# A change to a kernel

A Trainium2 kernel in Tile for eight cores. Each change is traced through the code before it is run; then its result is given, and at the end why.

## The inputs

From the reference program:

~~~python
kernel_name = 'mk_vit_tower_d1_tok_img1024_r4_9f3988'
~~~

The reference program's inputs, by name, type and shape, before any split over the cores:

~~~text
x: bfloat16 [4, 512, 256, 4]
L0_tok_weight: bfloat16 [256, 4]
L0_tok_weighted_sum: bfloat16 [256, 256]
L0_attn_W_qkv: bfloat16 [256, 768]
L0_attn_b_qkv: bfloat16 [768]
L0_attn_W_proj: bfloat16 [256, 256]
L0_attn_b_proj: bfloat16 [256]
L0_ffn_Wr: bfloat16 [256, 8]
L0_ffn_br: bfloat16 [8]
L0_ffn_W1: bfloat16 [8, 256, 1024]
L0_ffn_b1: bfloat16 [8, 1024]
L0_ffn_W2: bfloat16 [8, 1024, 256]
L0_ffn_b2: bfloat16 [8, 256]
~~~

## The kernel

This version passes the check below.

~~~python
import contextlib
import numpy as np
import ml_dtypes
from concourse import mybir
import concourse.bass as bass
from concourse.kernels.custom_comms import mesh
F = mybir.dt.float32
B = mybir.dt.bfloat16
I32 = mybir.dt.int32
AF = mybir.ActivationFunctionType
OP = mybir.AluOpType
AX = mybir.AxisListType
GROUPS = [list(range(8))]
BF = ml_dtypes.bfloat16
def input_shard_spec():
    return {"x": (("core_a", "core_b"), None, None, None)}
def _slopes():
    s = np.array([2.0 ** (-0.5 * (i + 1)) for i in range(16)], np.float32)
    return s.astype(BF).astype(np.float32)
def _constants():
    sl = _slopes()
    iloc = np.arange(256, dtype=np.float32)
    qc = np.zeros((2, 128, 4, 256), np.float32)
    kc = np.zeros((128, 4, 512), np.float32)
    for h in range(16):
        t, r = h // 4, 32 * (h % 4)
        for par in range(2):
            qc[par, r + 16, t, 128:] = sl[h]
            qc[par, r + 17, t, 128:] = -iloc[128:]
            qc[par, r + 18, t, :] = par * sl[h]
            qc[par, r + 19, t, :] = -iloc * par
        kc[r + 16, t, 0:128] = iloc[:128]
        kc[r + 17, t, 0:128] = sl[h]
        kc[r + 18, t, 256:] = iloc - 256
        kc[r + 19, t, 256:] = sl[h]
    p = np.arange(128)
    tri = np.minimum(p[None, :] - p[:, None], 0).astype(np.float32)
    slopes = np.array([2.0 ** (-0.5 * (i + 1)) for i in range(16)])
    decay = np.exp(slopes[None, :, None] * np.minimum(p[:, None, None] - p[None, None, :], 0)).astype(np.float32)
    eye = np.eye(128, dtype=np.float32)
    upper = (p[:, None] < p[None, :]).astype(np.float32)
    iota1 = np.broadcast_to(np.arange(1, 257, dtype=np.float32), (128, 256))
    misc = np.concatenate([eye, tri, upper, iota1], axis=1)
    pmask = np.zeros((8, 128, 8), np.float32)
    for r in range(8):
        pmask[r, :, :r] = 1.0
    onehot = np.zeros((8, 8, 256), np.float32)
    for e in range(8):
        onehot[e, e, :] = 1.0
    return qc, kc, decay, misc, pmask, onehot
def kernel(tc, ins, outs):
    nc = tc.nc
    qc_np, kc_np, se_np, misc_np, pmask_np, oh_np = _constants()
    qc_d = nc.inline_tensor(qc_np.astype(BF), name="c_qc")
    kc_d = nc.inline_tensor(kc_np.astype(BF), name="c_kc")
    se_d = nc.inline_tensor(se_np.astype(BF), name="c_se")
    misc_d = nc.inline_tensor(misc_np.astype(BF), name="c_misc")
    pmask_d = nc.inline_tensor(pmask_np, name="c_pmask")
    oh_d = nc.inline_tensor(oh_np.astype(BF), name="c_oh")
    xin = ins["x"][:, :, :, :].rearrange("b t i d -> (b t) (i d)")
    with (
        tc.tile_pool(name="sb", bufs=1) as sb,
        tc.tile_pool(name="wk", bufs=2) as wk,
        nc.allow_non_contiguous_dma(reason="small bias vectors"),
        contextlib.ExitStack() as phase,
    ):
        pbig = phase.enter_context(tc.tile_pool(name="pbig", bufs=2, space=bass.MemoryType.PSUM))
        psm = phase.enter_context(tc.tile_pool(name="psm", bufs=2, space=bass.MemoryType.PSUM))
        pacc = phase.enter_context(tc.tile_pool(name="pacc", bufs=2, space=bass.MemoryType.PSUM))
        def big(shape, dt=F):
            return pbig.tile(shape, dt, name="big", tag="big")
        def sm(shape, dt=F):
            return psm.tile(shape, dt, name="sm", tag="sm")
        def acc(shape, dt=F):
            return pacc.tile(shape, dt, name="acc", tag="acc")
        ET = mybir.EngineType
        pid = nc.sync.partition_id()
        half = pid % 2
        identt = sb.tile([128, 128], B, name="identt")
        wsb = sb.tile([128, 2, 256], B, name="wsb")
        wsm = sb.tile([128, 2, 4], B, name="wsm")
        xs = [sb.tile([128, 2, 1024], B, name=f"x{hf}") for hf in range(2)]
        wqkv = sb.tile([128, 2, 768], B, name="wqkv")
        qc = sb.tile([128, 4, 256], B, name="qc")
        kc = sb.tile([128, 4, 512], B, name="kc")
        decay = sb.tile([128, 16, 128], B, name="decay")
        misc = sb.tile([128, 640], B, name="misc")
        bv = sb.tile([128, 2], B, name="bv")
        wproj = sb.tile([128, 2, 256], B, name="wproj")
        bproj = sb.tile([1, 256], B, name="bproj")
        bpc = sb.tile([128, 2], B, name="bpc")
        br = sb.tile([128, 8], B, name="br")
        wr = sb.tile([128, 2, 8], B, name="wr")
        pmask = sb.tile([128, 8], F, name="pmask")
        b1p = sb.tile([128, 1024], B, name="b1p")
        b2p = sb.tile([128, 256], B, name="b2p")
        ohp = sb.tile([128, 8, 256], B, name="ohp")
        w1 = [sb.tile([128, 2, 1024], B, name=f"w1_{e}") for e in range(8)]
        w2 = [sb.tile([128, 8, 256], B, name=f"w2_{e}") for e in range(8)]
        bqkv = ins["L0_attn_b_qkv"]
        junk = sb.tile([128, 512], B, name="junk")
        brow = sb.tile([1, 2, 16, 32], B, name="brow")
        quarter = sb.tile([1, 2], B, name="quarter")
        nc.vector.memset(junk[:], 0.0)
        nc.vector.memset(brow[:], 0.0)
        nc.vector.memset(quarter[:, 0:1], 0.25)
        nc.vector.memset(quarter[:, 1:2], 1.0)
        wqk = sb.tile([128, 2, 2, 16, 32], B, name="wqk")
        nc.gpsimd.memset(wqk[:], 0.0)
        with tc.manual_schedule(engines={ET.SP}):
            nc.scalar.dma_start(out=identt[:], in_=misc_d[:, 0:128])
            nc.scalar.dma_start(out=wsb[:], in_=ins["L0_tok_weighted_sum"][:, :].rearrange("(b p) i -> p b i", p=128))
            nc.scalar.dma_start(out=wsm[:], in_=ins["L0_tok_weight"][:, :].rearrange("(b p) d -> p b d", p=128))
            for t in range(2):
                nc.sync.dma_start(out=xs[0][:, t, :], in_=xin[bass.ds(half * 256 + t * 128, 128), :])
            nc.sync.dma_start(out=xs[1][:], in_=xin[bass.ds((1 - half) * 256, 256), :].rearrange("(t p) f -> p t f", p=128))
            nc.scalar.dma_start(out=wqkv[:], in_=ins["L0_attn_W_qkv"][:, :].rearrange("(b p) f -> p b f", p=128))
            nc.sync.dma_start(out=qc[:], in_=qc_d[bass.ds(half, 1), :, :, :].rearrange("o p t q -> p (o t) q"))
            nc.scalar.dma_start(out=brow[:, :, :, 0:16], in_=bqkv[0:512].rearrange("(o w h d) -> o w h d", o=1, w=2, d=16))
            nc.sync.dma_start(out=kc[:], in_=kc_d[:, :, :])
            nc.sync.dma_start(out=bv[:], in_=bqkv[512:768].rearrange("(b p) -> p b", p=128))
            nc.sync.dma_start(out=decay[:], in_=se_d[:, :, :])
            nc.sync.dma_start(out=misc[:, 128:640], in_=misc_d[:, 128:640])
            nc.sync.dma_start(out=wproj[:], in_=ins["L0_attn_W_proj"][:, :].rearrange("(b p) f -> p b f", p=128))
            nc.sync.dma_start(out=bproj[:], in_=ins["L0_attn_b_proj"][:].rearrange("(o c) -> o c", o=1))
            nc.sync.dma_start(out=bpc[:], in_=ins["L0_attn_b_proj"][:].rearrange("(b p) -> p b", p=128))
            nc.sync.dma_start(out=br[:], in_=ins["L0_ffn_br"][:].partition_broadcast(128))
            nc.sync.dma_start(out=wr[:], in_=ins["L0_ffn_Wr"][:, :].rearrange("(b p) e -> p b e", p=128))
            nc.sync.dma_start(out=pmask[:], in_=pmask_d[bass.ds(pid, 1), :, :].rearrange("o p r -> (o p) r"))
            for e in range(8):
                nc.sync.dma_start(out=w1[e][:], in_=ins["L0_ffn_W1"][e, :, :].rearrange("(k p) h -> p k h", p=128))
                nc.sync.dma_start(out=w2[e][:], in_=ins["L0_ffn_W2"][e, :, :].rearrange("(k p) h -> p k h", p=128))
        ident = identt[:]
        upper = misc[:, 256:384]
        iota1 = misc[:, 384:640]
        dg = sb.tile([128, 2, 4, 128], B, name="dg")
        wsmf = sb.tile([128, 2, 4], F, name="wsmf")
        wt_hi = sb.tile([128, 2, 4, 256], B, name="wt_hi")
        wt_lo = sb.tile([128, 2, 4, 256], B, name="wt_lo")
        va = sb.tile([128, 4, 16, 17], B, name="va")
        mhalf = sb.tile([128, 2], F, name="mhalf")
        bqkf = sb.tile([128, 2, 4], F, name="bqkf")
        hnT = sb.tile([128, 2, 512], B, name="hnT")
        hres = sb.tile([128, 2, 256], F, name="hres")
        qa = sb.tile([128, 4, 256], B, name="qa")
        ka = sb.tile([128, 4, 512], B, name="ka")
        wflat = wqk[:].rearrange("p c w h d -> p c w (h d)")
        wbb = sb.tile([128, 2, 128], B, name="wbb")
        oT = sb.tile([128, 2, 768], B, name="oT")
        SW = sb.tile([128, 2, 768], B, name="SW")
        ones = sb.tile([128, 128], B, name="ones")
        avg = sb.tile([128, 128], B, name="avg")
        wrc = sb.tile([128, 2, 8], F, name="wrc")
        wrs = sb.tile([128, 2, 2, 8], B, name="wrs")
        wpT = sb.tile([128, 2, 256], B, name="wpT")
        wpr = sb.tile([128, 2, 8], F, name="wpr")
        wprs = sb.tile([128, 2, 2, 8], B, name="wprs")
        wts_ = sb.tile([128, 2, 2, 4, 8], B, name="wts_")
        wtr = sb.tile([128, 2, 4, 8], F, name="wtr")
        wtrs = sb.tile([128, 2, 2, 4, 8], B, name="wtrs")
        lres = sb.tile([128, 2, 8], F, name="lres")
        def token_weights(ib, ob, ps):
            nc.tensor.matmul(ps, wsb[:, ob, ib * 128:(ib + 1) * 128], dg[:, ob], start=True, stop=True)
            return wt_hi[:, ib, :, ob * 128:(ob + 1) * 128], wt_lo[:, ib, :, ob * 128:(ob + 1) * 128]
        xT = {}
        def turn_x(hf, t, copy):
            xp = (sm if hf == 0 else acc)([128, 8, 128], B)
            for ib in range(2):
                for d in range(4):
                    src = xs[hf][:, t, :].rearrange("p (b i d) -> p b i d", b=2, d=4)[:, ib, :, d]
                    nc.tensor.transpose(xp[:, ib * 4 + d, :], src, ident)
            xT[hf, t] = sb.tile([128, 8, 128], B, name=f"xT{hf}{t}")
            copy(xT[hf, t][:], xp[:])
        hps, hns = {}, {}
        stat = {}
        def tokens(hf, t, pool):
            hp = pool([128, 256])
            hps[hf, t] = hp
            for c in range(8):
                nc.tensor.matmul(hp[:], xT[hf, t][:, c, :], wt_hi[:, c // 4, c % 4, :], start=(c == 0), stop=(c == 7), skip_group_check=True)
        def moments(hf, t):
            hp = hps[hf, t]
            st = wk.tile([128, 6], F, name="st")
            mv = wk.tile([128, 2], F, name="mv")
            rstd = wk.tile([128, 1], F, name="rstd")
            nc.vector.bn_stats(st[:], hp[:])
            nc.vector.bn_aggr(mv[:], st[:])
            nc.vector.tensor_scalar(rstd[:], mv[:, 1:2], 1e-5, None, op0=OP.add)
            nc.gpsimd.tensor_tensor(rstd[:], rstd[:], mhalf[:, 0:1], op=OP.pow)
            stat[hf, t] = mv, rstd
        def normal(hf, t):
            hp, (mv, rstd) = hps[hf, t], stat[hf, t]
            hn = wk.tile([128, 256], B, name="hn")
            nc.vector.tensor_scalar(hn[:], hp[:], mv[:, 0:1], rstd[:], op0=OP.subtract, op1=OP.mult)
            hns[hf, t] = hn
        def turn_h(hf, t):
            tp = (big if hf == 0 else sm)([128, 2, 128], B)
            for cb in range(2):
                nc.tensor.transpose(tp[:, cb, :], hns[hf, t][:, cb * 128:(cb + 1) * 128], ident)
            c0 = hf * 256 + t * 128
            nc.vector.tensor_copy(hnT[:, :, c0:c0 + 128], tp[:])
        def queries(t, pool=sm):
            ps = pool([128, 256])
            for cb in range(2):
                nc.tensor.matmul(ps[:], wflat[:, cb, 0, t * 128:(t + 1) * 128], hnT[:, cb, 0:256], start=(cb == 0), stop=(cb == 1))
            nc.vector.scalar_tensor_tensor(qa[:, t, :], ps[:], bqkf[:, 0, t:t + 1], qc[:, t, :], op0=OP.add, op1=OP.add)
        def keys(hf, t, pool=sm):
            ps = pool([128, 256])
            cs = slice(hf * 256, hf * 256 + 256)
            for cb in range(2):
                nc.tensor.matmul(ps[:], wflat[:, cb, 1, t * 128:(t + 1) * 128], hnT[:, cb, cs], start=(cb == 0), stop=(cb == 1))
            nc.vector.scalar_tensor_tensor(ka[:, t, cs], ps[:], bqkf[:, 1, t:t + 1], kc[:, t, cs], op0=OP.add, op1=OP.add)
        def values(hf):
            ps = sm([128, 2, 256])
            for t in range(2):
                for cb in range(2):
                    c0 = hf * 256 + t * 128
                    nc.tensor.matmul(ps[:, t, :], hnT[:, cb, c0:c0 + 128], wqkv[:, cb, 512:768], start=(cb == 0), stop=(cb == 1))
            nc.scalar.copy(va[:, hf * 2:hf * 2 + 2, :, 0:16], ps[:].rearrange("p t (h d) -> p t h d", d=16))
        pv = []
        pts = {}
        def router_weights():
            ps = sm([128, 8])
            for cb in range(2):
                nc.tensor.matmul(ps[:], avg[:], wr[:, cb, :], start=(cb == 0), stop=(cb == 1))
            for cb in range(2):
                nc.vector.tensor_tensor(wrc[:, cb, :], wr[:, cb, :], ps[:], op=OP.subtract)
            nc.vector.tensor_copy(wrs[:, :, 0, :], wrc[:])
            nc.vector.tensor_tensor(wrs[:, :, 1, :], wrc[:], wrs[:, :, 0, :], op=OP.subtract)
            tp = sm([128, 2, 256], B)
            for a in range(2):
                for b in range(2):
                    nc.tensor.transpose(tp[:, b, a * 128:(a + 1) * 128], wproj[:, a, b * 128:(b + 1) * 128], ident)
            nc.vector.tensor_copy(wpT[:], tp[:])
        def router_fold():
            ps = sm([128, 2, 8])
            for a in range(2):
                for b in range(2):
                    for i in range(2):
                        nc.tensor.matmul(ps[:, a, :], wpT[:, b, a * 128:(a + 1) * 128], wrs[:, b, i, :], start=(b == 0 and i == 0), stop=(b == 1 and i == 1))
            nc.vector.tensor_copy(wpr[:], ps[:])
            nc.vector.tensor_copy(wprs[:, :, 0, :], wpr[:])
            nc.vector.tensor_tensor(wprs[:, :, 1, :], wpr[:], wprs[:, :, 0, :], op=OP.subtract)
        def residual(t):
            hp = hps[0, t]
            for c in range(8):
                nc.tensor.matmul(hp[:], xT[0, t][:, c, :], wt_lo[:, c // 4, c % 4, :], start=False, stop=False, skip_group_check=True)
            for cb in range(2):
                nc.tensor.matmul(hp[:], bv[:, cb:cb + 1].to_broadcast([128, 128]), wproj[:, cb, :], start=False, stop=False, skip_group_check=True)
            nc.tensor.matmul(hp[:], ones[0:1, :], bproj[:], start=False, stop=True, skip_group_check=True)
            nc.scalar.copy(hres[:, t, :], hp[:])
        def residual_fold():
            wt = wk.tile([128, 2, 4, 8], F, name="wt")
            nc.vector.tensor_tensor(wt[:], wsm[:].unsqueeze(3).to_broadcast([128, 2, 4, 8]), wrc[:].unsqueeze(2).to_broadcast([128, 2, 4, 8]), op=OP.mult)
            nc.vector.tensor_copy(wts_[:, :, 0], wt[:])
            nc.vector.tensor_tensor(wts_[:, :, 1], wt[:], wts_[:, :, 0], op=OP.subtract)
            ps = sm([128, 2, 4, 8])
            for ib in range(2):
                for ob in range(2):
                    for i in range(2):
                        nc.tensor.matmul(ps[:, ib], wsb[:, ob, ib * 128:(ib + 1) * 128], wts_[:, ob, i], start=(ob == 0 and i == 0), stop=(ob == 1 and i == 1))
            nc.vector.tensor_copy(wtr[:], ps[:])
            nc.vector.tensor_copy(wtrs[:, 0], wtr[:])
            nc.vector.tensor_tensor(wtrs[:, 1], wtr[:], wtrs[:, 0], op=OP.subtract)
        def residual_logits():
            ps = sm([128, 2, 8])
            for q in range(2):
                for c in range(8):
                    for i in range(2):
                        nc.tensor.matmul(ps[:, q, :], xT[0, q][:, c, :], wtrs[:, i, c // 4, c % 4, :], start=(c == 0 and i == 0), stop=False)
                for i in range(2):
                    for cb in range(2):
                        nc.tensor.matmul(ps[:, q, :], bv[:, cb:cb + 1].to_broadcast([128, 128]), wprs[:, cb, i, :], start=False, stop=False)
                        nc.tensor.matmul(ps[:, q, :], bpc[:, cb:cb + 1].to_broadcast([128, 128]), wrs[:, cb, i, :], start=False, stop=(i == 1 and cb == 1))
            nc.vector.tensor_copy(lres[:], ps[:])
        def scores(hf, pair):
            t, g = pair // 2, (pair % 2) * 2
            pt = sb.tile([128, 2, 2, 256], B, name=f"pt{hf}{pair}", tag="pt", bufs=6)
            ps = big([128, 2, 2, 256])
            for k in range(2):
                for a in range(2):
                    r = 32 * (g + a)
                    nc.tensor.matmul(ps[:, a, k, :], ka[r:r + 32, t, (hf * 2 + k) * 128:(hf * 2 + k + 1) * 128], qa[r:r + 32, t, :], start=True, stop=True, tile_position=(r, 0))
            nc.scalar.activation(pt[:], ps[:], AF.Exp)
            pts[hf, pair] = pt
        def fade(pair):
                pt = pts[0, pair]
                dgl = pt[:].rearrange("p a k (s q) -> p a (k s) q", q=128)[:, :, 0::3, :]
                nc.gpsimd.tensor_tensor(dgl, dgl, decay[:, pair * 2:pair * 2 + 2, :].unsqueeze(2).to_broadcast([128, 2, 2, 128]), op=OP.mult)
        def weighted(hf, pair):
            pt = pts[hf, pair]
            for a in range(2):
                h = pair * 2 + a
                for q in range(2):
                    for k in range(2):
                        if len(pv) < 2:
                            pv.append(acc([128, 16, 17]))
                        nc.tensor.matmul(pv[q][:, h, :], pt[:, a, k, q * 128:(q + 1) * 128], va[:, hf * 2 + k, h, :], start=(hf == 0 and h == 0 and k == 0), stop=(hf == 1 and k == 1), skip_group_check=True)
        with tc.manual_schedule(engines={ET.PE, ET.DVE, ET.Activation, ET.Pool}):
            wu = big([128, 512])
            for i in range(9):
                nc.tensor.matmul(wu[:], junk[:, 0:128], junk[:], start=True, stop=True)
            nc.gpsimd.memset(mhalf[:], -0.5)
            nc.vector.tensor_copy(wsmf[:], wsm[:])
            for ob in range(2):
                for d in range(4):
                    if ob == 1 and d >= 2:
                        nc.gpsimd.tensor_scalar(dg[:, ob, d, :], ident, wsmf[:, ob, d:d + 1], 0.0, op0=OP.mult, op1=OP.add)
                    else:
                        nc.vector.tensor_scalar(dg[:, ob, d, :], ident, wsmf[:, ob, d:d + 1], None, op0=OP.mult)
            lows = []
            for ob in range(2):
                for ib in range(2):
                    ps = (big, acc)[ob]([128, 512])
                    hi, lo = token_weights(ib, ob, ps[:])
                    if ib == 0:
                        nc.scalar.copy(hi, ps[:])
                    else:
                        nc.vector.tensor_copy(hi, ps[:])
                    lows.append((lo, ps, hi))
            turn_x(0, 0, nc.vector.tensor_copy)
            turn_x(0, 1, nc.scalar.copy)
            for lo, ps, hi in lows[2:]:
                nc.vector.tensor_tensor(lo, ps[:], hi, op=OP.subtract)
            nc.gpsimd.memset(va[:, :, :, 16:17], 1.0)
            for cb in range(2):
                nc.gpsimd.tensor_scalar(wqk[:, cb, 0, :, 0:16], wqkv[:, cb, 0:256].rearrange("p (h d) -> p h d", d=16), 0.25, 0.0, op0=OP.mult, op1=OP.add)
                nc.gpsimd.tensor_copy(wqk[:, cb, 1, :, 0:16], wqkv[:, cb, 256:512].rearrange("p (h d) -> p h d", d=16))
            nc.gpsimd.memset(ones[:], 1.0)
            tokens(0, 0, sm)
            moments(0, 0)
            bp = acc([128, 2, 4])
            for w_ in range(2):
                for t in range(4):
                    nc.tensor.matmul(bp[:, w_, t:t + 1], brow[:, w_, t * 4:(t + 1) * 4, :], quarter[:, w_:w_ + 1], start=True, stop=True)
            nc.scalar.copy(bqkf[:], bp[:])
            tokens(0, 1, sm)
            turn_x(1, 0, nc.scalar.copy)
            turn_x(1, 1, nc.scalar.copy)
            moments(0, 1)
            normal(0, 0)
            nc.vector.tensor_tensor(lows[0][0], lows[0][1][:], lows[0][2], op=OP.subtract)
            normal(0, 1)
            nc.vector.tensor_tensor(lows[1][0], lows[1][1][:], lows[1][2], op=OP.subtract)
            nc.gpsimd.memset(avg[:], 1.0 / 256.0)
            nc.gpsimd.memset(wbb[:], 0.0)
            nc.gpsimd.memset(oT[:], 0.0)
            nc.gpsimd.memset(SW[:], 0.0)
            nc.gpsimd.memset(b1p[:], 0.0)
            nc.gpsimd.memset(b2p[:], 0.0)
            nc.gpsimd.memset(ohp[:], 0.0)
            nc.sync.dma_start(out=b1p[0:8, :], in_=ins["L0_ffn_b1"][:, :])
            nc.sync.dma_start(out=b2p[0:8, :], in_=ins["L0_ffn_b2"][:, :])
            nc.sync.dma_start(out=ohp[0:8, :, :], in_=oh_d[:, :, :])
            turn_h(0, 0)
            tokens(1, 0, acc)
            turn_h(0, 1)
            queries(0, big)
            keys(0, 0, big)
            scores(0, 0)
            moments(1, 0)
            scores(0, 1)
            residual(0)
            residual(1)
            queries(1)
            keys(0, 1)
            tokens(1, 1, acc)
            values(0)
            normal(1, 0)
            moments(1, 1)
            queries(2)
            keys(0, 2)
            scores(0, 2)
            normal(1, 1)
            fade(0)
            turn_h(1, 0)
            scores(0, 3)
            fade(1)
            queries(3)
            keys(0, 3)
            turn_h(1, 1)
            weighted(0, 0)
            scores(0, 4)
            fade(2)
            keys(1, 0)
            weighted(0, 1)
            scores(0, 5)
            fade(3)
            values(1)
            weighted(0, 2)
            scores(0, 6)
            fade(4)
            keys(1, 1)
            weighted(0, 3)
            scores(0, 7)
            fade(5)
            keys(1, 2)
            weighted(0, 4)
            scores(1, 0)
            fade(6)
            keys(1, 3)
            weighted(0, 5)
            scores(1, 1)
            fade(7)
            weighted(0, 6)
            scores(1, 2)
            weighted(1, 0)
            router_weights()
            scores(1, 3)
            weighted(0, 7)
            weighted(1, 1)
            scores(1, 4)
            weighted(1, 2)
            router_fold()
            scores(1, 5)
            weighted(1, 3)
            residual_fold()
            scores(1, 6)
            weighted(1, 4)
            residual_logits()
            scores(1, 7)
            weighted(1, 5)
            weighted(1, 6)
            weighted(1, 7)
        h2 = sb.tile([128, 2, 256], F, name="h2")
        xnb = sb.tile([128, 2, 256], B, name="xnb")
        st2 = sb.tile([128, 2, 6], F, name="st2")
        mv2 = sb.tile([128, 2, 2], F, name="mv2")
        rstd2 = sb.tile([128, 2], F, name="rstd2")
        lg = sb.tile([128, 2, 8], F, name="lg")
        lgc = sb.tile([128, 2, 8], F, name="lgc")
        rs = sb.tile([128, 2, 16], F, name="rs")
        y = sb.tile([128, 2, 256], B, name="y")
        yT = [sb.tile([128, 2, 128], B, name=f"yT{q}") for q in range(2)]
        nmean = sb.tile([128, 2], F, name="nmean")
        nbias = sb.tile([128, 2], F, name="nbias")
        okm = sb.tile([128, 32], F, name="okm")
        okc = sb.tile([128, 1], F, name="okc")
        okb = sb.tile([128, 1], B, name="okb")
        bad = sb.tile([1, 4], I32, name="bad")
        pp = [None, None]
        def project(check):
            for q in range(2):
                nc.vector.reciprocal(rs[:, q, :], pv[q][:, :, 16])
                nc.vector.tensor_tensor(y[:, q, :].rearrange("p (h d) -> p h d", d=16), pv[q][:, :, 0:16], rs[:, q, :].unsqueeze(2).to_broadcast([128, 16, 16]), op=OP.mult)
            if check:
                nc.vector.tensor_scalar(okm[:], rs[:].rearrange("p q h -> p (q h)"), 1e-15, None, op0=OP.is_ge)
                nc.vector.scalar_tensor_tensor(okm[:], rs[:].rearrange("p q h -> p (q h)"), 1e15, okm[:], op0=OP.is_le, op1=OP.mult, accum_out=okc[:])
                nc.vector.tensor_copy(okb[:], okc[:])
            for q in range(2):
                tp = big([128, 2, 128], B)
                for cb in range(2):
                    nc.tensor.transpose(tp[:, cb, :], y[:, q, cb * 128:(cb + 1) * 128], ident)
                if q == 0:
                    nc.scalar.copy(yT[q][:], tp[:])
                else:
                    nc.vector.tensor_copy(yT[q][:], tp[:])
            if check:
                nc.tensor.matmul(okp, ones[:], okb[:], start=True, stop=True)
                nc.vector.tensor_scalar(bad[:, 0:1], lp[0:1, 2, 0:1], 4095.5, None, op0=OP.is_lt)
            for q in range(2):
                for cb in range(2):
                    nc.tensor.matmul(pp[q], yT[q][:, cb, :], wproj[:, cb, :], start=(cb == 0), stop=(cb == 1))
            for q in range(2):
                for cb in range(2):
                    for i in range(2):
                        nc.tensor.matmul(lp[:, q, :], yT[q][:, cb, :], wprs[:, cb, i, :], start=(cb == 0 and i == 0), stop=(cb == 1 and i == 1))
            for q in range(2):
                nc.vector.tensor_tensor(h2[:, q, :], pp[q], hres[:, q, :], op=OP.add)
                nc.vector.bn_stats(st2[:, q, :], h2[:, q, :])
            for q in range(2):
                nc.vector.bn_aggr(mv2[:, q, :], st2[:, q, :])
            nc.vector.tensor_scalar(rstd2[:], mv2[:, :, 1], 1e-5, None, op0=OP.add)
            nc.vector.tensor_tensor(lgc[:], lp[:, 0:2, :], lres[:], op=OP.add)
            nc.vector.tensor_scalar(nmean[:], mv2[:, :, 0], -1.0, None, op0=OP.mult)
            nc.gpsimd.tensor_tensor(rstd2[:], rstd2[:], mhalf[:, 0:2], op=OP.pow)
        def spin(n, pool=big):
            wu = pool([128, 512])
            for i in range(n):
                nc.tensor.matmul(wu[:, 0:128], junk[:, 0:128], junk[:, 0:128], start=True, stop=True)
        def exact_attention():
            tri = sb.tile([128, 4, 128], F, name="tri", tag="ptf", bufs=1)
            for hh in range(4):
                nc.vector.tensor_scalar(tri[:, hh, :], misc[:, 128:256], 2.0 ** (-0.5 * (hh + 1)), None, op0=OP.mult)
            qt = sb.tile([128, 256], B, name="qt", tag="pt", bufs=6)
            kt = sb.tile([128, 512], B, name="kt", tag="pt", bufs=6)
            with tc.For_i(0, 4, 1) as t:
                nc.vector.tensor_copy(qt[:], qa[:, bass.ds(t, 1), :].rearrange("p o q -> p (o q)"))
                nc.vector.tensor_copy(kt[:], ka[:, bass.ds(t, 1), :].rearrange("p o k -> p (o k)"))
                for hh in range(4):
                    r = 32 * hh
                    for q in range(2):
                        ps = big([128, 512])
                        nc.tensor.matmul(ps[:], qt[r:r + 32, q * 128:(q + 1) * 128], kt[r:r + 32, :], start=True, stop=True, tile_position=(r, 0))
                        dia = ps[:, q * 128:(q + 1) * 128]
                        nc.vector.tensor_tensor(dia, dia, tri[:, hh, :], op=OP.add)
                        mx = wk.tile([128, 1], F, name="mx")
                        nc.vector.reduce_max(mx[:], ps[:], axis=AX.X)
                        nc.vector.tensor_scalar(mx[:], mx[:], -1.0, None, op0=OP.mult)
                        pe = sb.tile([128, 512], B, name="pe", tag="pt", bufs=6)
                        nc.scalar.activation(pe[:], ps[:], AF.Exp, bias=mx[:])
                        tp = big([128, 4, 128], B)
                        for k in range(4):
                            nc.tensor.transpose(tp[:, k, :], pe[:, k * 128:(k + 1) * 128], ident)
                        pq = sb.tile([128, 4, 128], B, name="pq", tag="pt", bufs=6)
                        nc.vector.tensor_copy(pq[:], tp[:])
                        for k in range(4):
                            nc.tensor.matmul(pv[q][:, bass.ds(t * 4 + hh, 1), :], pq[:, k, :], va[:, k, bass.ds(t * 4 + hh, 1), :], start=(k == 0), stop=(k == 3))
                nc.vector.tensor_scalar(tri[:], tri[:], 0.25, None, op0=OP.mult)
        with tc.manual_schedule(engines={ET.PE, ET.DVE, ET.Activation, ET.Pool}):
            lp = acc0 = sm([128, 3, 8])
            ps = sm([128, 2, 256])
            pp = [ps[:, 0, :], ps[:, 1, :]]
            okp = lp[:, 2, 0:1]
            project(True)
            spin(8)
        flag = nc.values_load(bad[0:1, 0:1], min_val=0, max_val=1, skip_runtime_bounds_check_because="a comparison gives 0 or 1")
        with tc.If(flag > 0):
            exact_attention()
            project(False)
        top = sb.tile([128, 2, 8], F, name="top")
        ntop = sb.tile([128, 2], F, name="ntop")
        ex = sb.tile([128, 2, 8], F, name="ex")
        sel = sb.tile([128, 2, 8], B, name="sel")
        wts = sb.tile([128, 2, 8], F, name="wts")
        wsum = sb.tile([128, 2], F, name="wsum")
        rank1 = sb.tile([128, 2, 8], F, name="rank1")
        cnt = sb.tile([128, 8], F, name="cnt")
        cnti = sb.tile([1, 8], I32, name="cnti")
        offi = sb.tile([1, 8], I32, name="offi")
        scan = sb.tile([1, 8], F, name="scan")
        zero8 = sb.tile([1, 8], F, name="zero8")
        nc.gpsimd.memset(zero8[:], 0.0)
        warm = sb.tile([1, 1], F, name="warm")
        with tc.manual_schedule(engines={ET.PE, ET.DVE, ET.Activation}):
            nc.vector.tensor_tensor(nbias[:], nmean[:], rstd2[:], op=OP.mult)
            nc.scalar.activation(xnb[:, 0, :], h2[:, 0, :], AF.Identity, bias=nbias[:, 0:1], scale=rstd2[:, 0:1])
            for q in range(2):
                nc.vector.scalar_tensor_tensor(lg[:, q, :], lgc[:, q, :], rstd2[:, q:q + 1], br[:], op0=OP.mult, op1=OP.add)
            for q in range(2):
                nc.vector.max(top[:, q, :], lg[:, q, :])
            for q in range(2):
                nc.vector.tensor_scalar(sel[:, q, :], lg[:, q, :], top[:, q, 1:2], None, op0=OP.is_ge)
            spin(16)
            rk = sm([128, 3, 8])
            nc.tensor.matmul(rk[:, 2, :], ones[:], sel[:, 0, :], start=True, stop=False)
            nc.tensor.matmul(rk[:, 2, :], ones[:], sel[:, 1, :], start=False, stop=True)
            nc.tensor.matmul(rk[:, 0, :], upper, sel[:, 0, :], start=True, stop=True)
            nc.tensor.matmul(rk[:, 1, :], ones[:], sel[:, 0, :], start=True, stop=False)
            nc.tensor.matmul(rk[:, 1, :], upper, sel[:, 1, :], start=False, stop=True)
            spin(8)
            nc.vector.tensor_scalar(ntop[:], top[:, :, 0], -1.0, None, op0=OP.mult)
            nc.vector.tensor_scalar(xnb[:, 1, :], h2[:, 1, :], mv2[:, 1, 0:1], rstd2[:, 1:2], op0=OP.subtract, op1=OP.mult)
            for q in range(2):
                nc.scalar.activation(ex[:, q, :], lg[:, q, :], AF.Exp, bias=ntop[:, q:q + 1])
            nc.scalar.activation(warm[:], ex[0:1, 1, 0:1], AF.Gelu)
            nc.vector.tensor_scalar(cnti[:], rk[0:1, 2, :], 1.0, None, op0=OP.max)
            nc.vector.tensor_copy(cnt[:], rk[:, 2, :])
            nc.vector.scalar_tensor_tensor(rank1[:], rk[:, 0:2, :], 1.0, sel[:], op0=OP.add, op1=OP.mult)
        cnt_all = sb.tile([128, 8, 8], F, name="cnt_all")
        mesh.tile_mesh_allgather_device(tc, cnt_all[:], cnt[:], "R p f -> S p R f", replica_groups=GROUPS)
        phase.close()
        pm = phase.enter_context(tc.tile_pool(name="pm", bufs=1, space=bass.MemoryType.PSUM, reuse_waits="tile"))
        pn = [nc.tensor.shape_register(e) for e in range(8)]
        an = [nc.scalar.shape_register(e) for e in range(8)]
        dn = [nc.vector.shape_register(e) for e in range(8)]
        vals = {}
        def load_counts(et):
            _, vals[et] = nc.values_load_multi_w_load_instructions(cnti[0:1, :], engines=[et], min_val=1, max_val=256, skip_runtime_bounds_check_because="counts of 256 tokens, raised to at least 1")
        def set_shapes(eng, regs, et, e0, step):
            v = vals[et][e0 % 8:e0 % 8 + 4]
            eng.move_shape(regs[e0:e0 + 4], [[(1, n), (step, 2)] if step else [(1, n)] for n in v])
        def offsets():
            yield nc.vector.tensor_tensor_scan(scan[:], cnt[0:1, :], zero8[:], 0.0, op0=OP.add, op1=OP.add)
            yield nc.vector.tensor_tensor(scan[:], scan[:], cnt[0:1, :], op=OP.subtract)
            yield nc.vector.tensor_scalar(offi[:], scan[:], 512.0, None, op0=OP.min)
        offs = {}
        def load_offsets(et):
            _, offs[et] = nc.values_load_multi_w_load_instructions(offi[0:1, :], engines=[et], min_val=0, max_val=512, skip_runtime_bounds_check_because="lowered to at most 512")
        wb = sb.tile([128, 2, 128], F, name="wb")
        S = sb.tile([128, 8, 2, 256], B, name="S")
        ST = sb.tile([128, 8, 128], B, name="ST")
        osb = sb.tile([128, 4, 256], B, name="osb")
        ots = [sb.tile([128, 2, 256], B, name=f"ots{i}") for i in range(2)]
        for i in range(2):
            nc.gpsimd.memset(ots[i][:], 0.0)
        xgs = [sb.tile([128, 2, 256], B, name=f"xgs{i}") for i in range(2)]
        gT = [sb.tile([128, 8, 256], B, name=f"gT{i}") for i in range(2)]
        def select(e):
            for t in range(2):
                nc.vector.tensor_scalar(S[:, e, t, :], iota1, rank1[:, t, e:e + 1], None, op0=OP.is_equal)
        def weigh(e, eng, et):
            for t in range(2):
                if eng is nc.gpsimd:
                    eng.tensor_scalar(SW[:, t, bass.ds(offs[et][e], 256)], S[:, e, t, :], wb[:, t, e:e + 1], 0.0, op0=OP.mult, op1=OP.add)
                else:
                    eng.tensor_scalar(SW[:, t, bass.ds(offs[et][e], 256)], S[:, e, t, :], wb[:, t, e:e + 1], None, op0=OP.mult)
        tmp = sb.tile([128, 8, 8], F, name="tmp")
        base = sb.tile([128, 8], F, name="base")
        gr = sb.tile([128, 2, 8], F, name="gr")
        def gates():
            for q in range(2):
                yield nc.vector.scalar_tensor_tensor(wts[:, q, :], ex[:, q, :], 1.0, sel[:, q, :], op0=OP.mult, op1=OP.mult, accum_out=wsum[:, q:q + 1])
            yield nc.vector.reciprocal(wsum[:], wsum[:])
            yield nc.vector.tensor_tensor(wts[:], wts[:], wsum[:].unsqueeze(2).to_broadcast([128, 2, 8]), op=OP.mult)
        def keep():
            yield nc.vector.tensor_tensor(tmp[:], cnt_all[:].rearrange("p r e -> p e r"), pmask[:].unsqueeze(1).to_broadcast([128, 8, 8]), op=OP.mult)
            yield nc.vector.reduce_sum(base[:], tmp[:], axis=AX.X)
            yield nc.vector.tensor_tensor(gr[:], rank1[:], base[:].unsqueeze(1).to_broadcast([128, 2, 8]), op=OP.add)
            yield nc.vector.scalar_tensor_tensor(wb[:, :, 0:8], gr[:], 512.0, wts[:], op0=OP.is_le, op1=OP.mult)
        fin = pm.tile([128, 2, 256], F, name="fin")
        state = {}
        def gather(e):
            xg = pm.tile([128, 2, 256], F, name="xg", tag="xg", bufs=1)
            for cb in range(2):
                for t in range(2):
                    nc.tensor.matmul(xg[:, cb, :].shape_from_register(pn[e]), xnb[:, t, cb * 128:(cb + 1) * 128], S[:, e, t, :].shape_from_register(pn[e]), start=(t == 0), stop=(t == 1))
            nc.vector.tensor_copy(xgs[e % 2][:].shape_from_register(dn[e]), xg[:].shape_from_register(dn[e]))
        def first(e):
            for u in range(4):
                hp = pm.tile([128, 2, 256], F, name="hp", tag="hp", bufs=4)
                for k in range(2):
                    hb = u * 2 + k
                    o = hp[:, k, :].shape_from_register(pn[e])
                    nc.tensor.matmul(o, b1p[:, hb * 128:(hb + 1) * 128], ohp[:, e, :].shape_from_register(pn[e]), start=True, stop=False)
                    for cb in range(2):
                        nc.tensor.matmul(o, w1[e][:, cb, hb * 128:(hb + 1) * 128], xgs[e % 2][:, cb, :].shape_from_register(pn[e]), start=False, stop=(cb == 1))
                nc.scalar.activation(gT[e % 2][:, u * 2:(u + 1) * 2, :].shape_from_register(an[e]), hp[:].shape_from_register(an[e]), AF.Gelu)
        def second(e):
            op_ = pm.tile([128, 2, 256], F, name="op", tag="op", bufs=2)
            for cb in range(2):
                for hb in range(8):
                    nc.tensor.matmul(op_[:, cb, :].shape_from_register(pn[e]), w2[e][:, hb, cb * 128:(cb + 1) * 128], gT[e % 2][:, hb, :].shape_from_register(pn[e]), start=(hb == 0), stop=(hb == 7))
            nc.vector.tensor_copy(ots[e % 2][:].shape_from_register(dn[e]), op_[:].shape_from_register(dn[e]))
        def place(e):
            nc.vector.tensor_copy(oT[:, :, bass.ds(offs[ET.DVE][e], 256)], ots[e % 2][:])
        wTp = sb.tile([128, 2, 128], B, name="wTp")
        with tc.manual_schedule(engines={ET.PE, ET.DVE, ET.Activation, ET.Pool}):
            load_counts(ET.PE)
            set_shapes(nc.tensor, pn, ET.PE, 0, 0)
            load_counts(ET.Activation)
            set_shapes(nc.scalar, an, ET.Activation, 0, 256)
            set_shapes(nc.scalar, an, ET.Activation, 4, 256)
            off_, gate_, keep_ = offsets(), gates(), keep()
            select(0)
            load_counts(ET.DVE)
            set_shapes(nc.vector, dn, ET.DVE, 0, 256)
            next(off_)
            select(1)
            gather(0)
            next(off_)
            first(0)
            set_shapes(nc.tensor, pn, ET.PE, 4, 0)
            next(gate_)
            next(off_)
            gather(1)
            next(gate_)
            set_shapes(nc.vector, dn, ET.DVE, 4, 256)
            load_offsets(ET.DVE)
            load_offsets(ET.Pool)
            select(2)
            next(gate_)
            gather(2)
            select(3)
            next(gate_)
            for i in range(1, 9):
                if i < 8:
                    first(i)
                if i < 6:
                    gather(i + 2)
                if i == 1:
                    next(keep_)
                if 1 <= i < 5:
                    select(i + 3)
                if i == 1:
                    next(keep_)
                second(i - 1)
                if i == 1:
                    next(keep_)
                place(i - 1)
                if i == 1:
                    next(keep_)
                    nc.gpsimd.tensor_copy(wbb[:, :, 0:8], wb[:, :, 0:8])
                    for e in range(4):
                        weigh(e, nc.gpsimd, ET.Pool)
                if i == 5:
                    weigh(4, nc.vector, ET.DVE)
                if i == 6:
                    weigh(5, nc.vector, ET.DVE)
                    weigh(6, nc.vector, ET.DVE)
                if i == 7:
                    weigh(7, nc.vector, ET.DVE)
                if i == 6:
                    tp = pm.tile([128, 2, 128], B, name="xg", tag="xg", bufs=1)
                    for t in range(2):
                        nc.tensor.transpose(tp[:, t, :], wbb[:, t, :], ident)
                    nc.scalar.copy(wTp[:], tp[:])
                if i == 7:
                    for t in range(2):
                        nc.tensor.matmul(fin[:, t, :], wTp[:, t, :], b2p[:], start=(t == 0), stop=False, skip_group_check=True)
            for h in range(2):
                sp = pm.tile([128, 4, 128], B, name="xg", tag="xg", bufs=1)
                for j in range(4):
                    b = h * 2 + j // 2
                    nc.tensor.transpose(sp[:, j, :], SW[:, j % 2, b * 128:(b + 1) * 128], ident)
                nc.scalar.copy(ST[:, h * 4:(h + 1) * 4, :], sp[:])
            for b in range(4):
                tr = pm.tile([128, 256], F, name="hp", tag="hp", bufs=4)
                for cb in range(2):
                    nc.tensor.matmul(tr[:, cb * 128:(cb + 1) * 128], oT[:, cb, b * 128:(b + 1) * 128], ident, start=True, stop=True)
                if b % 2:
                    nc.scalar.copy(osb[:, b, :], tr[:])
                else:
                    nc.vector.tensor_copy(osb[:, b, :], tr[:])
            for b in range(4):
                for t in range(2):
                    nc.tensor.matmul(fin[:, t, :], ST[:, b * 2 + t, :], osb[:, b, :], start=False, stop=(b == 3), skip_group_check=True)
        res = sb.tile([128, 2, 256], B, name="res")
        nc.vector.tensor_tensor(res[:], fin[:], h2[:], op=OP.add)
        every = sb.tile([128, 8, 512], B, name="every")
        mesh.tile_mesh_allgather_device(tc, every[:], res[:].rearrange("p t c -> p (t c)"), "R p f -> S p R f", replica_groups=GROUPS)
        nc.sync.dma_start(
            out=outs[0][:, :, :].rearrange("b t c -> (b t) c").rearrange("(r t p) c -> p (r t) c", t=2, p=128),
            in_=every[:].rearrange("p r (t c) -> p (r t) c", t=2),
        )
~~~

## The check

Each version is built for the chip and then run in the instruction-level simulator with its race detector on. The run must end, and the outputs must be finite and agree with the reference within bounds. A version can fail by a data race, a semaphore race, a deadlock, NaN or inf, wrong values, a read of memory that it has not written, or a refusal by the build. The simulator fills memory that was never written with NaN and refuses most reads of bytes that still belong to an earlier tile. Tile gives a tile its slot at its first write; tiles of one tag take their slots in the order in which the code first writes them, while other ready work may be reordered; a deadlock over slots is found when the kernel is built. The race detector takes semaphore waits and drains, with what follows from them, as order. Queue order serves between TensorE's matmuls and transposes, except in the row-tile case below; on another engine it does not order a compute instruction's write after an earlier compute instruction's read, whatever the distance. It also counts as data races, when nothing orders them, two engines on one PSUM bank and 32-partition quadrant, reads included; two matmuls from different row tiles of one tiling mode into one bank and quadrant; and two Pool instructions in which different Q7 cores both read or both write the same 16 partitions, the cores being counted from each operand's start partition. A wait on an engine's compute instruction covers its earlier compute instructions. Most reads of SBUF or PSUM bytes last written under another tensor's name are refused, padding included.

## Change 1, to the kernel above

~~~diff
--- before.py
+++ after.py
@@ -262,17 +262,16 @@
             nc.vector.tensor_copy(wtr[:], ps[:])
             nc.vector.tensor_copy(wtrs[:, 0], wtr[:])
             nc.vector.tensor_tensor(wtrs[:, 1], wtr[:], wtrs[:, 0], op=OP.subtract)
-        def residual_logits():
-            ps = sm([128, 2, 8])
-            for q in range(2):
-                for c in range(8):
-                    for i in range(2):
-                        nc.tensor.matmul(ps[:, q, :], xT[0, q][:, c, :], wtrs[:, i, c // 4, c % 4, :], start=(c == 0 and i == 0), stop=False)
+        def residual_logits(q):
+            ps = sm([128, 8])
+            for c in range(8):
                 for i in range(2):
-                    for cb in range(2):
-                        nc.tensor.matmul(ps[:, q, :], bv[:, cb:cb + 1].to_broadcast([128, 128]), wprs[:, cb, i, :], start=False, stop=False)
-                        nc.tensor.matmul(ps[:, q, :], bpc[:, cb:cb + 1].to_broadcast([128, 128]), wrs[:, cb, i, :], start=False, stop=(i == 1 and cb == 1))
-            nc.vector.tensor_copy(lres[:], ps[:])
+                    nc.tensor.matmul(ps[:], xT[0, q][:, c, :], wtrs[:, i, c // 4, c % 4, :], start=(c == 0 and i == 0), stop=False)
+            for i in range(2):
+                for cb in range(2):
+                    nc.tensor.matmul(ps[:], bv[:, cb:cb + 1].to_broadcast([128, 128]), wprs[:, cb, i, :], start=False, stop=False)
+                    nc.tensor.matmul(ps[:], bpc[:, cb:cb + 1].to_broadcast([128, 128]), wrs[:, cb, i, :], start=False, stop=(i == 1 and cb == 1))
+            nc.vector.tensor_copy(lres[:, q, :], ps[:])
         def scores(hf, pair):
             t, g = pair // 2, (pair % 2) * 2
             pt = sb.tile([128, 2, 2, 256], B, name=f"pt{hf}{pair}", tag="pt", bufs=6)
@@ -396,6 +395,7 @@
             fade(5)
             keys(1, 2)
             weighted(0, 4)
+            router_weights()
             scores(1, 0)
             fade(6)
             keys(1, 3)
@@ -403,21 +403,21 @@
             scores(1, 1)
             fade(7)
             weighted(0, 6)
+            router_fold()
             scores(1, 2)
             weighted(1, 0)
-            router_weights()
+            residual_fold()
             scores(1, 3)
             weighted(0, 7)
             weighted(1, 1)
             scores(1, 4)
             weighted(1, 2)
-            router_fold()
+            residual_logits(0)
             scores(1, 5)
             weighted(1, 3)
-            residual_fold()
+            residual_logits(1)
             scores(1, 6)
             weighted(1, 4)
-            residual_logits()
             scores(1, 7)
             weighted(1, 5)
             weighted(1, 6)
@@ -541,14 +541,14 @@
                 nc.vector.max(top[:, q, :], lg[:, q, :])
             for q in range(2):
                 nc.vector.tensor_scalar(sel[:, q, :], lg[:, q, :], top[:, q, 1:2], None, op0=OP.is_ge)
-            spin(16)
+            spin(10)
             rk = sm([128, 3, 8])
             nc.tensor.matmul(rk[:, 2, :], ones[:], sel[:, 0, :], start=True, stop=False)
             nc.tensor.matmul(rk[:, 2, :], ones[:], sel[:, 1, :], start=False, stop=True)
             nc.tensor.matmul(rk[:, 0, :], upper, sel[:, 0, :], start=True, stop=True)
             nc.tensor.matmul(rk[:, 1, :], ones[:], sel[:, 0, :], start=True, stop=False)
             nc.tensor.matmul(rk[:, 1, :], upper, sel[:, 1, :], start=False, stop=True)
-            spin(8)
+            spin(6)
             nc.vector.tensor_scalar(ntop[:], top[:, :, 0], -1.0, None, op0=OP.mult)
             nc.vector.tensor_scalar(xnb[:, 1, :], h2[:, 1, :], mv2[:, 1, 0:1], rstd2[:, 1:2], op0=OP.subtract, op1=OP.mult)
             for q in range(2):
@@ -645,24 +645,25 @@
             select(0)
             load_counts(ET.DVE)
             set_shapes(nc.vector, dn, ET.DVE, 0, 256)
+            gather(0)
+            select(1)
+            set_shapes(nc.tensor, pn, ET.PE, 4, 0)
             next(off_)
-            select(1)
-            gather(0)
-            next(off_)
+            next(gate_)
             first(0)
-            set_shapes(nc.tensor, pn, ET.PE, 4, 0)
-            next(gate_)
+            select(2)
             next(off_)
             gather(1)
             next(gate_)
+            next(off_)
+            next(gate_)
+            select(3)
+            gather(2)
+            next(gate_)
+            load_offsets(ET.Pool)
             set_shapes(nc.vector, dn, ET.DVE, 4, 256)
             load_offsets(ET.DVE)
-            load_offsets(ET.Pool)
-            select(2)
-            next(gate_)
-            gather(2)
-            select(3)
-            next(gate_)
+            next(keep_)
             for i in range(1, 9):
                 if i < 8:
                     first(i)
@@ -674,22 +675,18 @@
                     select(i + 3)
                 if i == 1:
                     next(keep_)
-                second(i - 1)
-                if i == 1:
-                    next(keep_)
-                place(i - 1)
+                if i == 8:
+                    sp = pm.tile([128, 8, 128], B, name="xg", tag="xg", bufs=1)
+                    for j in range(8):
+                        nc.tensor.transpose(sp[:, j, :], SW[:, j % 2, (j // 2) * 128:(j // 2 + 1) * 128], ident)
+                    nc.vector.tensor_copy(ST[:], sp[:])
                 if i == 1:
                     next(keep_)
                     nc.gpsimd.tensor_copy(wbb[:, :, 0:8], wb[:, :, 0:8])
-                    for e in range(4):
+                    for e in range(8):
                         weigh(e, nc.gpsimd, ET.Pool)
-                if i == 5:
-                    weigh(4, nc.vector, ET.DVE)
-                if i == 6:
-                    weigh(5, nc.vector, ET.DVE)
-                    weigh(6, nc.vector, ET.DVE)
-                if i == 7:
-                    weigh(7, nc.vector, ET.DVE)
+                second(i - 1)
+                place(i - 1)
                 if i == 6:
                     tp = pm.tile([128, 2, 128], B, name="xg", tag="xg", bufs=1)
                     for t in range(2):
@@ -699,24 +696,16 @@
                     for t in range(2):
                         nc.tensor.matmul(fin[:, t, :], wTp[:, t, :], b2p[:], start=(t == 0), stop=False, skip_group_check=True)
             for h in range(2):
-                sp = pm.tile([128, 4, 128], B, name="xg", tag="xg", bufs=1)
+                tr = pm.tile([128, 2, 256], B, name="hp", tag="hp", bufs=4)
                 for j in range(4):
                     b = h * 2 + j // 2
-                    nc.tensor.transpose(sp[:, j, :], SW[:, j % 2, b * 128:(b + 1) * 128], ident)
-                nc.scalar.copy(ST[:, h * 4:(h + 1) * 4, :], sp[:])
-            for b in range(4):
-                tr = pm.tile([128, 256], F, name="hp", tag="hp", bufs=4)
-                for cb in range(2):
-                    nc.tensor.matmul(tr[:, cb * 128:(cb + 1) * 128], oT[:, cb, b * 128:(b + 1) * 128], ident, start=True, stop=True)
-                if b % 2:
-                    nc.scalar.copy(osb[:, b, :], tr[:])
-                else:
-                    nc.vector.tensor_copy(osb[:, b, :], tr[:])
-            for b in range(4):
-                for t in range(2):
+                    nc.tensor.transpose(tr[:, j // 2, (j % 2) * 128:(j % 2 + 1) * 128], oT[:, j % 2, b * 128:(b + 1) * 128], ident)
+                (nc.vector.tensor_copy, nc.scalar.copy)[h](osb[:, h * 2:h * 2 + 2, :], tr[:])
+            res = sb.tile([128, 2, 256], B, name="res")
+            for t in range(2):
+                for b in range(4):
                     nc.tensor.matmul(fin[:, t, :], ST[:, b * 2 + t, :], osb[:, b, :], start=False, stop=(b == 3), skip_group_check=True)
-        res = sb.tile([128, 2, 256], B, name="res")
-        nc.vector.tensor_tensor(res[:], fin[:], h2[:], op=OP.add)
+                nc.vector.tensor_tensor(res[:, t, :], fin[:, t, :], h2[:, t, :], op=OP.add)
         every = sb.tile([128, 8, 512], B, name="every")
         mesh.tile_mesh_allgather_device(tc, every[:], res[:].rearrange("p t c -> p (t c)"), "R p f -> S p R f", replica_groups=GROUPS)
         nc.sync.dma_start(
~~~

### Trace

1. Hunks in order, facts only.
 - `residual_logits(q)`: one `sm` tile `[128, 8]` per q in place of one `[128, 2, 8]`; writes `lres[:, q, :]`.
 - Schedule: `router_weights`, `router_fold` and `residual_fold` move earlier; `residual_logits(0)` and `(1)` stand before `scores(1, 5)` and `scores(1, 6)`.
 - `spin(16)` becomes `spin(10)`, `spin(8)` becomes `spin(6)`; tag `big`.
 - Expert prologue: reorders `gather`, `select`, `next(off_)`, `next(gate_)`, `set_shapes`, `load_offsets`; one `next(keep_)` now precedes the loop.
 - Loop: the `SW` transposes move to i == 8 as one `[128, 8, 128]` bf16 `xg` tile; all eight `weigh` calls go to Pool at i == 1; `second` and `place` follow them.
 - Tail: `oT` is turned by transposes into two bf16 `hp` tiles; the fin loops swap; `res` is added per t.

2. Are the residual logits complete? For each q, the only start is at c == 0, i == 0; 16 matmuls accumulate, then 8 more, with stop at i == 1, cb == 1. The group covers columns 0:8 alone in its bank, so no second group clears its bits. `lres[:, 0, :]` and `lres[:, 1, :]` are both written before `nc.vector.tensor_tensor(lgc[:], lp[:, 0:2, :], lres[:], ...)`. Closed.

3. Do the moved router helpers read unwritten bytes? `router_weights` reads `avg` (memset before `turn_h(0, 0)`), `wr` and `wproj` (loaded at the top). `router_fold` reads `wpT` and `wrs`, written by `router_weights` before `scores(1, 0)`. `residual_fold` reads `wrc`, `wsm` and `wsb`, and writes `wtrs`. `residual_logits(0)` comes after both folds, so `wtrs` and `wprs` exist. `sm` has two slots, and each tile is evacuated by DVE inside its own helper. Closed. The spin counts only alter how many matmuls write a junk `big` tile.

4. Do the generators have enough steps, in the right order? `offsets` has three yields; `next(off_)` is now met three times, all before `load_offsets(ET.Pool)`, so `offi` is written when loaded. `gates` has four yields (two, then the reciprocal, then the product); four `next(gate_)` calls stand before the loop. `keep` has four yields: one before the loop, one early in trip i == 1, one after `select(4)`, one in the block just before `weigh`. The fourth writes `wb[:, :, 0:8]`, directly before `nc.gpsimd.tensor_copy(wbb[:, :, 0:8], wb[:, :, 0:8])`. Closed.

5. Are shape registers set before use? `gather(0)` uses `pn[0]` and `dn[0]`, set by the calls for e0 = 0 above it. `pn[4:8]` are set before `first(0)`, `dn[4:8]` before the loop, and `an[0:8]` at the start. `gather(4)` first occurs at i == 2. Closed. `gather(0)`, `(1)` and `(2)` also follow `select(0)`, `select(1)` and `select(2)`.

6. Which `S` planes exist when the eight `weigh` calls are reached? The producer is `nc.vector.tensor_scalar(S[:, e, t, :], iota1, rank1[:, t, e:e + 1], ...)` in `select(e)`. The consumer is `eng.tensor_scalar(SW[...], S[:, e, t, :], wb[:, t, e:e + 1], 0.0, ...)`.
 Before the loop: `select(0)`, `select(1)`, `select(2)`, `select(3)`.
 Trip i == 1: `first(1)`, `gather(3)`, a keep step, `select(4)` from `select(i + 3)`, a keep step, then the last keep step and `for e in range(8): weigh(e, nc.gpsimd, ET.Pool)`.
 So planes 0 to 4 are written. `weigh(5)`, `weigh(6)` and `weigh(7)` are traced while planes 5, 6 and 7 have no writer.
 Their writers come in trips i == 2, 3 and 4: `select(5)`, `select(6)`, `select(7)`. The line `if 1 <= i < 5:` is unchanged.

7. Could another line fill those planes? `S = sb.tile([128, 8, 2, 256], B, name="S")` has no memset; the `memset` calls nearby cover `ots`, and earlier ones cover `oT` and `SW`. Only `select` writes `S`.
 Could scheduling move the selects ahead of the weighs? Dependencies follow the traced order, so `select(5)` is a write after the Pool read in `weigh(5)` and must wait for it; DVE and Pool are also in `manual_schedule`. The dependency preserves the wrong order instead of repairing it.
 Thus this is not an unordered pair: `weigh(5)` reads 128 partitions by 256 bf16 values per t that were never written. The tag `S` has one tile in the `sb` pool, open all through, so no earlier tile's data stands there under its name. In the simulator such bytes are NaN; multiplied by `wb` they remain NaN and would go into `SW`. The old code had `weigh(5)` at i == 6, after `select(5)` at i == 2, so only the move breaks it. Every core meets it, whatever the token counts.

8. Does the DVE wait on Pool close a cycle? `weigh` needs `wb`, `offs[ET.Pool]` and `S`, all of earlier DVE work or of nothing; `select(5)` waits for the Pool read, and Pool waits for no later DVE instruction. No cycle appears.

9. Remaining PSUM places. `sp` is 8 × 128 × 2 = 2048 bytes, one bank; its `xg` slot was last used by `tp` at i == 6, copied to `wTp` by ScalarE. Banks: fin 1, xg 1, hp 4, op 2, total 8. `tr` is bf16 like `oT`, so the transpose output keeps its input's dtype; it fills 1024 bytes, in unit-step runs of 128. The Trainium skill says such a transpose writes two 2-byte slots as one word, which even, aligned runs satisfy. Index `b * 2 + t` in `ST` matches `j`, with b = j // 2 and t = j % 2.

10. Does the DVE add on `fin[:, 0, :]` collide with PE writing `fin[:, 1, :]` in the same bank? Both are in one tensor, whose same-bank accesses by two engines are serialised, so the t == 1 matmuls wait for the add. The start flag stays on t == 0 at i == 7, so t == 1 overwrites cleared bits and later adds. Closed, apart from time lost.

11. Weighing. The only fault found is step 6: `weigh(5)` to `weigh(7)` read planes of `S` before any `select` writes them, certain on every schedule. The immediate failure is the read of never-written memory; the NaN in `SW` and the output would be its consequence, so a report of NaN is the next likeliest form. A race is unlikely since the later selects are ordered after the reads.

Verdict before the run: it reads memory that it has not written, or goes out of bounds (chance of passing: 3 in 100).

### Result

The version read memory that it had not written, or went out of bounds.

~~~text
concourse.bass_interp.WorkerFailure: Worker process crashed during simulation: 1 (exit code 1), 2 (exit code 1), 3 (exit code 1), 4 (exit code 1), 5 (exit code 1), 7 (exit code 1)
Worker 1 raised RuntimeError: Attempt to read data for sbuf tensor S_1201 (id: 167) accessed memory that's uninitialized
(The other workers' errors are in this exception's `raised`, and on stderr.)
~~~

## Trying a fix

Step 6 found this fault: the message's `S_1201` is tile `S`, whose planes 5 to 7 `range(8)` makes Pool weigh in trip 1. A repair must put each `weigh(e)` after `select(e)`; keeping those three on Pool in trips 2 to 4 preserves the change's intent.

~~~diff
--- before.py
+++ after.py
@@ -684,6 +684,8 @@
                     next(keep_)
                     nc.gpsimd.tensor_copy(wbb[:, :, 0:8], wb[:, :, 0:8])
-                    for e in range(8):
+                    for e in range(5):
                         weigh(e, nc.gpsimd, ET.Pool)
+                if 2 <= i < 5:
+                    weigh(i + 3, nc.gpsimd, ET.Pool)
                 second(i - 1)
                 place(i - 1)
~~~

Planes 0 to 4 exist in trip 1, and `select(i + 3)` precedes each later `weigh(i + 3)`. All eight weighs remain in ascending order, so overlapping windows of `SW` keep their overwrite order, and all precede its transposes in trip 8. No tile or PSUM bank is added, and DVE needs nothing later from Pool. The remaining risk is a fault in the rewritten tail or prologue that the first failure hid; their counts and bank total come out right. Chance of passing: 88 in 100.

The patched version passed the check.

The run confirms that weighing planes 5 to 7 on Pool in trips 2 to 4, each after its `select`, ends the refused read, and that nothing behind it fails the check; the patched version was not run on a chip. It cures the fault and adds no wait beyond producer before consumer. It gives up only the gathering of all eight weighs in trip 1; all stay on Pool.

## Why change 1 failed

The deciding rule, that a plane must be written before it is read, comes from the check. Tile keeps a late writer behind an earlier-traced read of the same bytes, so it could not mend the order. Before the change, planes 4 to 7 were weighed by DVE in trips 5 to 7, after their selects.

A chip would be harmed as well (not run): Pool would multiply whatever bytes lay in SBUF into `SW`, and so into the output.

The trace in hindsight. The forecast of the trace was right, by the real cause. Step 6 decided it, and step 7 ruled out a memset and a reordering.

Recounted: three `next(off_)`, four `next(gate_)`, four `next(keep_)`; 16 plus 8 matmuls per q; `sp` 2048 bytes; 1 + 1 + 4 + 2 = 8 banks.

The result settles step 11's doubt over the form: the refusal of the read came before any report of NaN. The patched version keeps everything closed in steps 2 to 5, 9 and 10, so its pass agrees with those closures in the simulator.

To carry over. When per-expert consumers are gathered into one earlier loop trip, find for each index where its producer is traced, and check that this point, in an earlier trip or earlier in the same one, precedes the consumer; Tile orders a late producer after the read.
